# A change to a kernel

A Trainium2 kernel in raw Bass. Each change is traced through the code before it is run; then its result is given, and at the end why.

## The inputs

From the reference program:

~~~python
kernel_name = 'mk_lm_tower_d1_tok_ids256_r4_29c906'
~~~

The reference program's inputs, by name, type and shape:

~~~text
x: int32 [8, 512]
L0_tok_token_emb: float32 [8000, 64]
L0_tok_instr_emb: float32 [1024, 64]
L0_tok_arg_emb: float32 [1024, 64]
L0_tok_gamma: float32 [64]
L0_tok_beta: float32 [64]
L0_attn_Wcq: float32 [64, 96]
L0_attn_q_norm_w: float32 [96]
L0_attn_Wq_nope: float32 [96, 512]
L0_attn_Wq_rope: float32 [96, 1024]
L0_attn_Wckv: float32 [64, 32]
L0_attn_kv_norm_w: float32 [32]
L0_attn_Wk_nope: float32 [32, 512]
L0_attn_Wv: float32 [32, 512]
L0_attn_Wk_rope: float32 [64, 64]
L0_attn_W_imp: float32 [64, 1]
L0_attn_Wsel_k: float32 [64, 1536]
L0_attn_Wsel_v: float32 [64, 512]
L0_attn_Wwin_k: float32 [64, 1536]
L0_attn_Wwin_v: float32 [64, 512]
L0_attn_Wgate: float32 [64, 3]
L0_attn_Wproj: float32 [512, 64]
L0_ffn_router_w: float32 [8, 64]
L0_ffn_w1: float32 [8, 64, 64]
L0_ffn_b1: float32 [8, 64]
L0_ffn_w2: float32 [8, 64, 64]
L0_ffn_b2: float32 [8, 64]
~~~

## The kernel

This version passes the check below. Parts that the changes do not touch are left out, as marked.

~~~python
import concourse.bass as bass
from concourse import mybir
from contextlib import ExitStack
B, T, C = 8, 512, 64
P = 128
NT = T // P
TILES = B * NT
NH, NOPE, ROPE, VD = 16, 32, 64, 32
HD = NOPE + ROPE
CQ, CKV = 96, 32
KEEP = 128
QW = NOPE + ROPE + NOPE
LAT = CQ + CKV + ROPE
LATP = LAT + NOPE
NE = 8
NEXT_ID = 5
NEG = -3.0e38
PARTS = [(0, 4), (4, 6), (6, B)]
PARTS_FFN = [(0, 5), (5, B)]
PSCALE = 2.0 ** 15
K_ID, K_MASK, K_COS, K_SIN, K_IOTA, K_TRI, K_END = 0, 128, 384, 704, 1024, 1152, 1216
ARGS = ["x", "L0_tok_token_emb", "L0_tok_instr_emb", "L0_tok_arg_emb", "L0_tok_gamma", "L0_tok_beta",
# ... lines 23 to 26 left out
def tower(nc, d, out):
    fp32, bf16, fp16, i32 = mybir.dt.float32, mybir.dt.bfloat16, mybir.dt.float16, mybir.dt.int32
    ALU, ACT, AX = mybir.AluOpType, mybir.ActivationFunctionType, mybir.AxisListType
    ds = bass.ds
    ctx = ExitStack()
    with ctx:
        def sb(name, shape, dt=fp32):
            return ctx.enter_context(nc.sbuf_tensor(name, shape, dt))
        def ps(name, shape):
            return ctx.enter_context(nc.psum_tensor(name, shape, fp32))
        def sem(name):
            return ctx.enter_context(nc.semaphore(name))
        cst = sb("cst", [P, K_END])
        ident = cst[:, K_ID:K_ID + P]
# ... lines 41 to 109 left out
        kk = [sb(f"kk{i}", [P, 5, P]) for i in range(2)]
        work = big[:].rearrange("p a n -> p (a n)")
        NPR, NRT, NOB = 7 * P, 2 * 5 * ROPE, NT * 3 * VD
        pr = [work[:, i * NPR:(i + 1) * NPR] for i in range(2)]
        pT = [work[:, (2 + i) * NPR:(3 + i) * NPR].bitcast(fp16).rearrange("p (c n) -> p c n", c=2) for i in range(2)]
# ... lines 115 to 118 left out
        qT = [sb(f"qT{i}", [P, T]) for i in range(2)]
        kwT = [sb(f"kwT{i}", [P, T]) for i in range(2)]
        ksT = [sb(f"ksT{i}", [P, KEEP]) for i in range(2)]
# ... lines 122 to 136 left out
        S = [ps(f"S{i}", [P, 1024]) for i in range(2)]
        PT = ps("PT", [P, 1024])
        O = ps("O", [P, 512])
        X = ps("X", [P, 512])
        s = {n: sem(n) for n in [
            "ld_x", "ld_cst", "ld_w", "ld_wimp", "gathered0", "gathered1", "gathered2", "kconst",
            "dve_chain", "pool_chain", "act_chain", "pe_chain",
            "pos_ready", "posT", "idx_ready", "emb_summed", "var_ready", "std_ready", "xn_ready",
            "xnT_psum", "xnT_sb", "lat_psum", "lat_sb", "lat_rsqrt", "lat_done", "imp_sb", "imp_psum", "rank_ready", "rank_psum", "rank_sb",
            "gsum_psum", "gexp_in", "gexp_out", "wq_scaled", "wT_psum", "wT_sb", "wabs_psum", "wabs_sb",
            "phaseA", "zero_rows", "wrow_ready", "wbound_psum", "wv_scaled", "wqk_split", "x_low", "x_rows", "x_sel", "ones_col",
            "ld_lat", "ld_rank", "ld_xnT", "onehot_ready", "k1_moved",
            "v_psum", "v_act", "v_dve", "v_high", "v_split",
            "scores_ready", "max_ready", "probs_ready", "pT_psum", "pT_hi", "pT_sb", "pv_done", "comb_done",
            "coef_chain", "osum_part", "osum_done",
            "x_ready", "x_evac", "rope_tmp", "rope_q", "rope_k",
            "oT_psum", "oT_act", "oT_dve", "attn_psum", "h_done",
            "t2_psum", "t2_sb", "rl_psum", "rexp_in", "rexp_out", "comb_ready", "pairsel_ready", "cT_psum", "cT_sb",
            "ffn_h", "ffn_gelu", "ffn_cb", "ffn_hs", "ffn_y", "ffn_yT", "ffn_back", "ffn_out1", "ffn_out", "stored"]}
        block = ctx.enter_context(nc.Block())
        class Chain:
            def __init__(self, eng, name):
                self.eng, self.sem, self.n = eng, s[name], 0
            def link(self, ins):
                ins.then_inc(self.sem, 1)
                self.n += 1
                self.eng.wait_ge(self.sem, self.n)
        VBANK = [S[0][:, 0:512], S[0][:, 512:1024], S[1][:, 0:512], S[1][:, 512:1024]]
        TBANK = [X[0:C, :], S[0][0:C, 0:512]]
        LEAD = ["cq", "k1", "qp0", "qp1", "sel", "kp0", "kp1", "qT0", "kT0", "sT0", "qT1"]
        NX = (NH - 2) * 5 + 2 + len(LEAD)
        def x_index(p, kind):
            return 5 * p + ["sT", "kT", "qp", "kp", "qT"].index(kind)
        def x_lead(kind):
            return LEAD.index(kind) - len(LEAD)
        def xbase(b):
            return b * NX + len(LEAD)
        def kblocks(t):
            return (t + 1) * P, KEEP, (P if t == 0 else 2 * P)
        @block.sync
        def _(sp):
            def ld(dst, src, name):
                sp.dma_start(dst, src).then_inc(s[name], 16)
# ... lines 180 to 215 left out
            def load_latents(b):
                sp.dma_start(lat_b[:], lat_all[:, ds(b * NT, NT), :]).then_inc(s["ld_lat"], 16)
                sp.dma_start(xn_b[:], xn_all[:, ds(b * NT * C, NT * C)].rearrange("p (t c) -> p t c", t=NT)).then_inc(s["ld_lat"], 16)
            def load_ranks(b):
                sp.dma_start(rank_b[:], rankT[:, ds(b, 1), :].rearrange("p a t -> p (a t)")).then_inc(s["ld_rank"], 16)
            def load_rows(b):
                sp.dma_start(xnT_b[0:C], xnT_all[0:C, ds(b * T, T)]).then_inc(s["ld_xnT"], 16)
# ... lines 223 to 226 left out
            with sp.Fori(0, B - 1) as b:
                sp.wait_ge(s["x_ready"], xbase(b) + x_lead("sel") + 1)
                load_latents(b + 1)
                load_ranks(b + 1)
                sp.wait_ge(s["x_ready"], xbase(b) + x_index(NH - 3, "kp") + 1)
                load_rows(b + 1)
            out_v = out.rearrange("b (t p) c -> b p t c", p=P)
# ... lines 234 to 239 left out
        def _(g):
# ... lines 241 to 244 left out
            for i in range(2):
                g.memset(kk[i][:, :, 0:NOPE], 0.0).then_inc(s["kconst"], 1)
            g.memset(lat_all[:, :, LAT:LATP], 0.0).then_inc(s["kconst"], 1)
            for i in range(2):
# ... lines 249 to 253 left out
            for b in range(B):
                for t in range(NT):
                    for a in range(3):
                        r = (b * NT + t) * C
                        g.indirect_dma_start(
                            out=big[:, a, r:r + C], out_offset=None, in_=tables[a],
                            in_offset=bass.IndirectOffsetOnAxis(ap=idx[:, a, t, b:b + 1], axis=0),
                        ).then_inc(s[f"gathered{[b_lo <= b < b_hi for b_lo, b_hi in PARTS].index(True)}"], 16)
            kr = lat_all[:, :, CQ + CKV:LAT].rearrange("p (b t) r -> p b t r", b=B)
            hf, hb = ROPE // 2, B // 2
# ... lines 264 to 277 left out
            for lo, hi, f in ((0, CQ, st[:, 2, 0:TILES]), (CQ, P, st[:, 2, TILES:])):
                g.tensor_tensor(lat_all[:, :, lo:hi], lat_all[:, :, lo:hi],
                                f.unsqueeze(2).to_broadcast([P, TILES, hi - lo]), ALU.mult).then_inc(s["lat_done"], 1)
            def rope(src, tmp, done, tiles, base_tmp):
                v = src[:, 0:tiles, NOPE:HD]
                g.tensor_tensor(tmp[:, 0, 0:tiles, :], v, cos5[:, 0:tiles, :], ALU.mult)
                g.tensor_tensor(tmp[:, 1, 0:tiles, :], v, sin5[:, 0:tiles, :], ALU.mult).then_inc(s["rope_tmp"], 1)
                g.wait_ge(s["rope_tmp"], base_tmp)
                hf = ROPE // 2
                g.tensor_tensor(src[:, 0:tiles, NOPE:NOPE + hf], tmp[:, 0, 0:tiles, 0:hf], tmp[:, 1, 0:tiles, hf:ROPE], ALU.subtract)
                g.tensor_tensor(src[:, 0:tiles, NOPE + hf:HD], tmp[:, 0, 0:tiles, hf:ROPE], tmp[:, 1, 0:tiles, 0:hf], ALU.add).then_inc(done, 1)
            def rope_q(par, b, hh, x):
                g.wait_ge(s["x_evac"], x + 2)
                rope(qs[par], rt[0], s["rope_q"], NT, b * (2 * NH) + hh * 2 + 1)
            def rope_k(par, b, hh, x):
                g.wait_ge(s["x_evac"], x + 2)
                rope(kk[par], rt[1], s["rope_k"], 5, b * (2 * NH) + hh * 2 + 2)
            def branch_sum(par, b, hh):
                g.wait_ge(s["comb_done"], b * NH + hh + 2)
                g.wait_ge(s["osum_done"], b * NH + hh + 2)
                g.tensor_tensor(osum[:], obr[par][:, :, 0, :], obr[par][:, :, 1, :], ALU.add).then_inc(s["osum_part"], 1)
                g.wait_ge(s["osum_part"], b * NH + hh + 1)
                g.tensor_tensor(o_b[:, :, ds(hh * VD, VD)], osum[:], obr[par][:, :, 2, :], ALU.add).then_inc(s["osum_done"], 1)
            def split_values(par, b, hh):
                V = vall[:, :, ds(hh * VD, VD)]
                g.tensor_copy(vh[par][:, 0, :, 0:VD], V).then_inc(s["v_high"], 1)
                g.wait_ge(s["v_high"], b * NH + hh + 1)
                g.nop(nofuse=True)
                g.tensor_tensor(vh[par][:, 1, :, 0:VD], V, vh[par][:, 0, :, 0:VD], ALU.subtract).then_inc(s["v_split"], 1)
            def split_first(b):
                g.wait_ge(s["v_act"], b * 5 + 5)
                g.wait_ge(s["v_dve"], b * 4 + 4)
                g.nop(nofuse=True)
                split_values(0, b, 0)
            rope_q(0, 0, 0, xbase(0) + x_lead("qp0"))
            rope_k(0, 0, 0, xbase(0) + x_lead("kp0"))
            rope_q(1, 0, 1, xbase(0) + x_lead("qp1"))
            rope_k(1, 0, 1, xbase(0) + x_lead("kp1"))
            split_first(0)
            def heads(b):
                with g.Fori(0, NH // 2 - 1) as hp:
                    for par in range(2):
                        split_values(1 - par, b, hp * 2 + (par + 1))
                        rope_q(par, b, hp * 2 + (par + 2), xbase(b) + hp * 10 + x_index(par, "qp"))
                        rope_k(par, b, hp * 2 + (par + 2), xbase(b) + hp * 10 + x_index(par, "kp"))
                        branch_sum(par, b, hp * 2 + par)
            with g.Fori(0, B - 1) as b:
                heads(b)
                split_values(1, b, NH - 1)
                branch_sum(0, b, NH - 2)
                rope_q(0, b + 1, 0, xbase(b + 1) + x_lead("qp0"))
                rope_k(0, b + 1, 0, xbase(b + 1) + x_lead("kp0"))
                rope_q(1, b + 1, 1, xbase(b + 1) + x_lead("qp1"))
                branch_sum(1, b, NH - 1)
                rope_k(1, b + 1, 1, xbase(b + 1) + x_lead("kp1"))
                split_first(b + 1)
            heads(B - 1)
            split_values(1, B - 1, NH - 1)
            branch_sum(0, B - 1, NH - 2)
            branch_sum(1, B - 1, NH - 1)
        @block.scalar
        def _(act):
            def copy(dst, src):
                return nc.scalar.activation(dst, src, ACT.Copy)
            act.sem_inc(s["x_evac"], 1)
            act.sem_inc(s["probs_ready"], 2)
            k = 0
            for b_lo, b_hi in PARTS:
                n = (b_hi - b_lo) * NT
                for _i in range(2):
                    k += 1
                    act.wait_ge(s["var_ready"], k)
                    nc.scalar.activation(st[:, 1, 0:n], st[:, 0, 0:n], ACT.Sqrt).then_inc(s["std_ready"], 1)
                for b in range(b_lo, b_hi):
                    act.wait_ge(s["xnT_psum"], b + 1)
                    copy(xnT_all[0:C, b * T:(b + 1) * T], TBANK[b % 2]).then_inc(s["xnT_sb"], 1)
                for b in range(b_lo, b_hi):
                    for k2 in range(2):
                        act.wait_ge(s["lat_psum"], 2 * b + k2 + 1)
                        src = [S[1], PT][b % 2][:, 512 * k2:512 * k2 + 2 * (LAT + 3)].rearrange("p (t c) -> p t c", t=2)
                        n = b * NT + 2 * k2
                        for t in range(2):
                            row = (n + t) // NT if (n + t) // NT < 7 else 8
                            sq = vall[:, row, (n + t) % NT * P:(n + t) % NT * P + P]
                            nc.scalar.activation(sq[:, 0:CQ], src[:, t, 0:CQ], ACT.Square, accum_out=st[:, 5, n + t:n + t + 1])
                            nc.scalar.activation(sq[:, CQ:P], src[:, t, CQ:P], ACT.Square,
                                                 accum_out=st[:, 5, TILES + n + t:TILES + n + t + 1])
                        copy(gl_all[:, n:n + 2, :], src[:, :, LAT:LAT + 3])
                        copy(lat_all[:, n:n + 2, 0:LAT], src[:, :, 0:LAT]).then_inc(s["lat_sb"], 1)
            act.wait_ge(s["var_ready"], 2 * len(PARTS) + 1)
            nc.scalar.activation(st[:, 1, :], st[:, 0, :], ACT.Sqrt).then_inc(s["std_ready"], 1)
            act.wait_ge(s["gexp_in"], 1)
            nc.scalar.activation(gate_all[:], gate_all[:], ACT.Exp).then_inc(s["gexp_out"], 1)
            def evac(dst, src, x):
                act.wait_ge(s["x_ready"], x + 1)
                copy(dst, src).then_inc(s["x_evac"], 1)
            def evac_q(par, x):
                act.wait_ge(s["x_ready"], x + 1)
                nc.scalar.activation(qs[par][:], X[:, 0:512].rearrange("p (t q) -> p t q", t=NT), ACT.Copy,
                                     scale=qkinv[:, 0:1]).then_inc(s["x_evac"], 1)
            def evac_k(par, x):
                act.wait_ge(s["x_ready"], x + 1)
                nc.scalar.activation(kk[par][:, :, NOPE:P], X[:, 0:5 * HD].rearrange("p (t q) -> p t q", t=5), ACT.Copy,
                                     scale=qkinv[:, 1:2]).then_inc(s["x_evac"], 1)
            def probs(u, t, b, U):
                n1, n2, n3 = kblocks(t)
                par = u % 2
                act.wait_ge(s["max_ready"], U + 1)
                act.wait_ge(s["pT_psum"], U + 1)
                for k, (lo, n) in enumerate(((0, n1), (4 * P, n2), (5 * P, n3))):
                    last = nc.scalar.activation(pr[par][:, lo:lo + n], S[par][:, lo:lo + n], ACT.Exp,
                                                bias=negm[par][:, k:k + 1], scale=-1.0)
                last.then_inc(s["probs_ready"], 1)
            def take_hi(u, t, U):
                par = u % 2
                n1, n2, n3 = kblocks(t)
                act.wait_ge(s["pT_psum"], U + 3)
                act.wait_ge(s["pv_done"], U + 1)
                for lo, n in ((0, n1), (4 * P, P + n3)):
                    nc.scalar.activation(pT[par][:, 0, lo:lo + n], PT[:, lo:lo + n], ACT.Copy, scale=PSCALE).then_inc(s["pT_hi"], 1)
            def turn(b, U, xb, p, last, nxt=None):
                for t in range(NT):
                    u = p * NT + t
                    if t == 0 and last < 2:
                        evac(ksT[1 - p][:], X[:, 0:KEEP], xb + x_index(0, "sT"))
                        evac(kwT[1 - p][:], X[:, 0:T], xb + x_index(0, "kT"))
                    if t == 1 and last < 1:
                        evac_q(p, xb + x_index(0, "qp"))
                    if t == 2 and last < 1:
                        evac_k(p, xb + x_index(0, "kp"))
                    if t == 3 and last < 1:
                        evac(qT[p][:], X[:, 0:T], xb + x_index(0, "qT"))
                    if nxt is not None and last in (1, 2):
                        lead(LEAD[:7], (t - 1 if last == 1 else t + 3), nxt)
                    if last < 2 or t < 3:
                        take_hi(u + 1, (t + 1) % NT, U + t + 1)
                    if nxt is not None and last == 2 and t >= 2:
                        if t == 2:
                            act.wait_ge(s["v_split"], b * NH + NH)
                        value(b + 1, (t - 2) * 2)
                    if last < 2 or t < 1:
                        probs(u + 3, (t + 3) % NT, b, U + t + 3)
            def value(b, i):
                act.wait_ge(s["v_psum"], b * 9 + i + 1)
                copy(vall[:, i, :], VBANK[i % 4]).then_inc(s["v_act"], 1)
            def lead(kinds, i, nxt):
                if not 0 <= i < len(kinds):
                    return
                kind = kinds[i]
                x = nxt + LEAD.index(kind)
                if kind == "cq":
                    evac(cqT[0:CQ, 0, :], X[0:CQ, 0:T], x)
                elif kind == "k1":
                    evac(k1n[:], X[:, 0:T], x)
                elif kind == "sel":
                    evac(selxT[0:C], X[0:C, 0:KEEP], x)
                elif kind[:2] == "qp":
                    evac_q(int(kind[2]), x)
                elif kind[:2] == "kp":
                    evac_k(int(kind[2]), x)
            def behind(b, nxt, U, first):
                def attended(c):
                    act.wait_ge(s["oT_psum"], (b - 1) * 4 + c + 1)
                    copy(oT[:, c, :], PT[:, 0:512]).then_inc(s["oT_act"], 1)
                evac(qT[0][:], X[:, 0:T], nxt + LEAD.index("qT0"))
                value(b, 4)
                evac(kwT[0][:], X[:, 0:T], nxt + LEAD.index("kT0"))
                value(b, 6)
                evac(ksT[0][:], X[:, 0:KEEP], nxt + LEAD.index("sT0"))
                value(b, 8)
                evac(qT[1][:], X[:, 0:T], nxt + LEAD.index("qT1"))
                if not first:
                    attended(0)
                probs(0, 0, b, U)
                if not first:
                    attended(2)
                probs(1, 1, b, U + 1)
                take_hi(0, 0, U)
                probs(2, 2, b, U + 2)
            for i in range(7):
                lead(LEAD, i, 0)
            value(0, 0)
            value(0, 2)
            behind(0, 0, 0, True)
            def heads(b):
                with act.Fori(0, NH // 2 - 1) as hp:
                    for p in range(2):
                        turn(b, b * (NH * NT) + hp * 8 + p * NT, xbase(b) + hp * 10 + p * 5, p, 0)
            def last_heads(b, nxt):
                for p in range(2):
                    turn(b, b * (NH * NT) + (NH - 2 + p) * NT, xbase(b) + (NH - 2 + p) * 5, p, 1 + p, nxt)
            with act.Fori(0, B - 1) as b:
                heads(b)
                nxt = xbase(b + 1) - len(LEAD)
                last_heads(b, nxt)
                behind(b + 1, nxt, (b + 1) * (NH * NT), False)
            heads(B - 1)
            last_heads(B - 1, None)
            for c in range(0, 4, 2):
                act.wait_ge(s["oT_psum"], (B - 1) * 4 + c + 1)
                copy(oT[:, c, :], PT[:, 0:512]).then_inc(s["oT_act"], 1)
            for b in range(B):
                for i, (b_lo, b_hi) in enumerate(PARTS_FFN):
                    if b == (0, 2)[i]:
                        act.wait_ge(s["var_ready"], 2 * len(PARTS) + 2 + i)
                        n = (b_hi - b_lo) * NT
                        nc.scalar.activation(st[:, 1, 0:n], st[:, 0, 0:n], ACT.Sqrt).then_inc(s["std_ready"], 1)
                act.wait_ge(s["t2_psum"], b + 1)
                copy(xnT_all[0:C, b * T:(b + 1) * T], TBANK[b % 2])
                copy(xnT_all[C:P, b * T:(b + 1) * T], TBANK[b % 2]).then_inc(s["t2_sb"], 1)
            act.wait_ge(s["rexp_in"], 1)
            nc.scalar.activation(scr[:, 0:TILES * NE], scr[:, 0:TILES * NE], ACT.Exp).then_inc(s["rexp_out"], 1)
            for b in range(B):
                act.wait_ge(s["cT_psum"], b + 1)
                copy(cT_all[:, b * T:(b + 1) * T], PT[0:3 * NE, (b % 2) * 512:(b % 2) * 512 + 512]).then_inc(s["cT_sb"], 1)
            def gelus(b):
                for c in range(4):
                    act.wait_ge(s["ffn_h"], b * 4 + c + 1)
                    act.wait_ge(s["ffn_hs"], b * 4 + c + 1)
                    nc.scalar.activation(hT[c], S[c // 2][:, (c % 2) * 512:(c % 2) * 512 + 512], ACT.Gelu,
                                         bias=b1[:, c:c + 1]).then_inc(s["ffn_gelu"], 1)
            def take_y(b, first):
                act.wait_ge(s["ffn_y"], b + 1)
                if not first:
                    act.wait_ge(s["ffn_back"], b)
                copy(yT, O[0:C, :]).then_inc(s["ffn_yT"], 1)
            gelus(0)
            gelus(1)
# ... lines 506 to 511 left out
        def _(dve):
            v = nc.vector
            ch = Chain(dve, "dve_chain")
            L = ch.link
# ... lines 516 to 585 left out
            def bc(ap, shape):
                return ap.to_broadcast(shape)
            def rsqrt(n, k):
                a, r, y, z = (st[:, i, 0:n] for i in (0, 1, 2, 3))
                dve.wait_ge(s["std_ready"], k)
                L(v.reciprocal(y, r))
                L(v.tensor_tensor(z, y, y, ALU.mult))
                L(v.tensor_tensor(z, z, a, ALU.mult))
                L(v.tensor_scalar(z, z, -0.5, 1.5, ALU.mult, ALU.add))
                L(v.tensor_tensor(y, y, z, ALU.mult))
# ... lines 596 to 619 left out
            def latent_factors():
                dve.wait_ge(s["lat_sb"], 2 * B)
                v.tensor_scalar(st[:, 0, 0:TILES], st[:, 5, 0:TILES], 1.0 / CQ, 1e-6, ALU.mult, ALU.add)
                v.tensor_scalar(st[:, 0, TILES:], st[:, 5, TILES:], 1.0 / CKV, 1e-6, ALU.mult, ALU.add).then_inc(s["var_ready"], 1)
                rsqrt(2 * TILES, 2 * len(PARTS) + 1)
                dve.sem_inc(s["lat_rsqrt"], 1)
            def gates_in():
                dve.wait_ge(s["gsum_psum"], 1)
                L(v.tensor_reduce(gate_all[:], O[:, 0:TILES * 3].rearrange("p (b t g) -> p b g t", b=B, t=NT), op=ALU.add, axis=AX.X))
                L(v.tensor_reduce(st[:, 4, 0:B], gate_all[:], op=ALU.max, axis=AX.X))
                L(v.tensor_tensor(gate_all[:], gate_all[:], bc(st[:, 4, 0:B].unsqueeze(2), [P, B, 3]), ALU.subtract))
                v.tensor_scalar(gate_all[:], gate_all[:], 1.0 / T, None, ALU.mult).then_inc(s["gexp_in"], 1)
            def gates_out():
                dve.wait_ge(s["gexp_out"], 1)
                L(v.tensor_reduce(st[:, 4, 0:B], gate_all[:], op=ALU.add, axis=AX.X))
                L(v.reciprocal(st[:, 5, 0:B], st[:, 4, 0:B]))
                L(v.tensor_scalar(st[:, 5, 0:B], st[:, 5, 0:B], vscale[:, 0:1], None, ALU.mult))
                L(v.tensor_tensor(gate_all[:], gate_all[:], bc(st[:, 5, 0:B].unsqueeze(2), [P, B, 3]), ALU.mult))
            def low_cq(x):
                dve.wait_ge(s["x_evac"], x + 2)
                v.scalar_tensor_tensor(cqT[0:CQ, 1, :], X[0:CQ, 0:T], 1.0, cqT[0:CQ, 0, :], ALU.mult, ALU.subtract).then_inc(s["x_low"], 1)
            def split_rows(b):
                dve.wait_ge(s["ld_xnT"], b * 16 + 16)
                v.tensor_copy(xh[0:C], xnT_b[0:C]).then_inc(s["x_rows"], 1)
                dve.wait_ge(s["x_rows"], b * 2 + 1)
                v.tensor_tensor(xh[C:P], xnT_b[0:C], xh[0:C], ALU.subtract).then_inc(s["x_rows"], 1)
            def split_selected(b, x):
                dve.wait_ge(s["x_evac"], x + 2)
                v.tensor_copy(selh[0:C], selxT[0:C]).then_inc(s["x_sel"], 1)
                dve.wait_ge(s["x_sel"], b * 2 + 1)
                v.tensor_tensor(selh[C:P], selxT[0:C], selh[0:C], ALU.subtract).then_inc(s["x_sel"], 1)
# ... lines 651 to 672 left out
            def maxima(u, t, U):
                par = u % 2
                n1, n2, n3 = kblocks(t)
                dve.wait_ge(s["scores_ready"], U + 1)
                dve.nop(nofuse=True)
                for k, (lo, n, m) in enumerate(((0, n1, mask_c[:, T - n1:T]), (4 * P, n2, mask_c[:, 0:n2]),
                                                (5 * P, n3, mask_w[:, 2 * P - n3:2 * P]))):
                    z = S[par][:, lo:lo + n]
                    last = v.tensor_tensor_reduce(out=z, in0=z, in1=m, scale=-1.0, scalar=3.0e38, op0=ALU.add, op1=ALU.min,
                                                  accum_out=negm[par][:, k:k + 1])
                last.then_inc(s["max_ready"], 1)
            def take_lo(u, t, U):
                par = u % 2
                n1, n2, n3 = kblocks(t)
                for k, (lo, n) in enumerate(((0, n1), (4 * P, P + n3))):
                    dve.wait_ge(s["pT_hi"], 2 * U + k + 1)
                    last = v.scalar_tensor_tensor(pT[par][:, 1, lo:lo + n], PT[:, lo:lo + n], PSCALE, pT[par][:, 0, lo:lo + n],
                                                  ALU.mult, ALU.subtract)
                last.then_inc(s["pT_sb"], 1)
            def combine(par, b, H):
                dve.wait_ge(s["pv_done"], H * NT + 6)
                o3 = O[:, 0:NT * 3 * (VD + 1)].rearrange("p (a d) -> p a d", d=VD + 1)
                v.reciprocal(rinv[:].rearrange("p t k -> p (t k)").unsqueeze(2), o3[:, :, VD:VD + 1]).then_inc(s["coef_chain"], 1)
                dve.wait_ge(s["coef_chain"], H * 2 + 1)
                v.tensor_tensor(coef[:], rinv[:], bc(gate_all[:, ds(b, 1), :], [P, NT, 3]), ALU.mult).then_inc(s["coef_chain"], 1)
                dve.wait_ge(s["coef_chain"], H * 2 + 2)
                dve.wait_ge(s["osum_done"], H + 1)
                v.tensor_tensor(obr[par][:].rearrange("p t k d -> p (t k) d"),
                                o3[:, :, 0:VD],
                                bc(coef[:].rearrange("p t k -> p (t k)").unsqueeze(2), [P, NT * 3, VD]),
                                ALU.mult).then_inc(s["comb_done"], 1)
            def value(b, i):
                dve.wait_ge(s["v_psum"], b * 9 + i + 1)
                v.tensor_copy(vall[:, i, :], VBANK[i % 4]).then_inc(s["v_dve"], 1)
            def turn(b, H, p, last, nxt=None):
                U = H * NT
                for t in range(NT):
                    u = p * NT + t
                    if nxt is not None and last == 1 and t == 1:
                        low_cq(nxt + LEAD.index("cq"))
                    if nxt is not None and last == 1 and t == 3:
                        split_rows(b + 1)
                    if nxt is not None and last == 2 and t == 2:
                        split_selected(b + 1, nxt + LEAD.index("sel"))
                    if last < 2 or t < 1:
                        maxima(u + 3, (t + 3) % NT, U + t + 3)
                    if last < 2 or t < 3:
                        take_lo(u + 1, (t + 1) % NT, U + t + 1)
                    if nxt is not None and last == 2 and t >= 2:
                        if t == 2:
                            dve.wait_ge(s["v_split"], H + 1)
                        value(b + 1, (t - 2) * 2 + 1)
                combine(p, b, H)
            def mark_selected(b):
                dve.wait_ge(s["ld_rank"], b * 16 + 16)
                v.tensor_tensor(onehot[:], bc(iota_row.unsqueeze(1), [P, NT, KEEP]),
                                bc(rank_b[:].unsqueeze(2), [P, NT, KEEP]), ALU.is_equal).then_inc(s["onehot_ready"], 1)
            def attended(b, c):
                dve.wait_ge(s["oT_psum"], b * 4 + c + 1)
                v.tensor_copy(oT[:, c, :], PT[:, 512:1024]).then_inc(s["oT_dve"], 1)
            def residual(b):
                dve.wait_ge(s["attn_psum"], b + 1)
                hb = h_all[:, ds(b * (NT * C), NT * C)]
                v.tensor_tensor(hb, O[:, 0:NT * C], hb, ALU.add).then_inc(s["h_done"], 1)
            def behind(b, U, first):
                dve.wait_ge(s["x_evac"], xbase(b) + x_lead("k1") + 2)
                v.tensor_copy(k1T[:], k1n[:]).then_inc(s["k1_moved"], 1)
                value(b, 5)
                value(b, 7)
                if not first:
                    attended(b - 1, 1)
                maxima(0, 0, U)
                if not first:
                    attended(b - 1, 3)
                maxima(1, 1, U + 1)
                if not first:
                    residual(b - 1)
                maxima(2, 2, U + 2)
                take_lo(0, 0, U)
# ... lines 752 to 757 left out
            def heads(b):
                with dve.Fori(0, NH // 2 - 1) as hp:
                    turn(b, b * NH + hp * 2, 0, 0)
                    turn(b, b * NH + hp * 2 + 1, 1, 0)
# ... lines 762 to 775 left out
            for i, (b_lo, b_hi) in enumerate(PARTS_FFN):
                layernorm(xn_all, h_all, 2 * len(PARTS) + 2 + i, b_lo * NT, b_hi * NT).then_inc(s["xn_ready"], 1)
            n = TILES * NE
            e3 = scr[:, 0:n].rearrange("p (n e) -> p n e", e=NE)
# ... lines 780 to 821 left out
            def expert_scale(b):
                for c in range(4):
                    dve.wait_ge(s["ffn_cb"], b * 4 + c + 1)
                    dve.wait_ge(s["ffn_gelu"], b * 4 + c + 1)
                    v.tensor_tensor(hs[c], hT[c], PT[:, (c % 2) * 512:(c % 2) * 512 + 512], ALU.mult).then_inc(s["ffn_hs"], 1)
            def finish(b, y):
                dve.wait_ge(s["ffn_back"], b + 1)
                v.tensor_tensor(y, X[:, 0:NT * C], xn_all[:, ds(b * (NT * C), NT * C)], ALU.add).then_inc(s["ffn_out1"], 1)
                dve.wait_ge(s["ffn_out1"], b + 1)
                hb = h_all[:, ds(b * (NT * C), NT * C)]
                v.tensor_tensor(hb, y, hb, ALU.add).then_inc(s["ffn_out"], 1)
# ... lines 833 to 838 left out
        def _(pe):
# ... lines 840 to 861 left out
            pe.wait_ge(s["wrow_ready"], 1)
            mm(PT[:, 0:3], ones[:], wrow[:, 7:10], start=True, stop=True).then_inc(s["wbound_psum"], 1)
            def transposes(name, sb_name, b_lo=0, b_hi=B, behind_evac=None):
                for b in range(b_lo, b_hi):
                    if b >= 2:
                        pe.wait_ge(s[sb_name], b - 1)
                    for t in range(NT):
                        n_ = (b * NT + t) * C
                        last = tp(TBANK[b % 2][:, t * P:(t + 1) * P], xn_all[:, n_:n_ + C], ident)
                    last.then_inc(s[name], 1)
                    if behind_evac is not None and b >= 1:
                        pe.wait_ge(s[sb_name], b)
                        behind_evac(b - 1)
# ... lines 875 to 895 left out
            mm(O[:, 0:TILES * 3], ones[:], gl_all[:].rearrange("p n g -> p (n g)"), start=True, stop=True).then_inc(s["gsum_psum"], 1)
            def x_wait(x):
                pe.wait_ge(s["x_evac"], x + 1)
            def q_proj(h, x):
                x_wait(x)
                pe.nop(nofuse=True)
                for t in range(NT):
                    for c, a in ((0, 0), (0, 1), (1, 0)):
                        last = mm(X[:, t * QW:(t + 1) * QW], cqT[:, c, t * P:(t + 1) * P],
                                  wqh[:, a].rearrange("c h q -> c (h q)")[:, ds(h * QW, QW)], start=(c + a == 0), stop=(c == 1))
                last.then_inc(s["x_ready"], 1)
            def k_proj(h, x):
                x_wait(x)
                pe.nop(nofuse=True)
                for t in range(NT):
                    for a in range(2):
                        mm(X[:, t * HD:(t + 1) * HD], xh[:, t * P:(t + 1) * P],
                           wkw[:, a].rearrange("c h q -> c (h q)")[:, ds(h * HD, HD)], start=(a == 0), stop=(a == 1))
                for a in range(2):
                    last = mm(X[:, NT * HD:5 * HD], selh[:], wks[:, a].rearrange("c h q -> c (h q)")[:, ds(h * HD, HD)],
                              start=(a == 0), stop=(a == 1))
                last.then_inc(s["x_ready"], 1)
            def q_turn(par, x, H):
                x_wait(x)
                pe.wait_ge(s["rope_q"], H + 1)
                for t in range(NT):
                    last = tp(X[:, t * P:(t + 1) * P], qs[par][:, t, :], ident)
                last.then_inc(s["x_ready"], 1)
            def k_turn(par, x, H):
                x_wait(x)
                pe.wait_ge(s["rope_k"], H + 1)
                for t in range(NT):
                    last = tp(X[:, t * P:(t + 1) * P], kk[par][:, t, :], ident)
                last.then_inc(s["x_ready"], 1)
            def s_turn(par, x, H):
                x_wait(x)
                pe.wait_ge(s["rope_k"], H + 1)
                tp(X[:, 0:P], kk[par][:, 4, :], ident).then_inc(s["x_ready"], 1)
            def lead(kind, b, nxt):
                x = nxt + LEAD.index(kind)
                if kind == "cq":
                    x_wait(x)
                    pe.wait_ge(s["ld_lat"], b * 32 + 32)
                    for t in range(NT):
                        last = tp(X[0:CQ, t * P:(t + 1) * P], lat_b[:, t, 0:CQ], ident)
                    last.then_inc(s["x_ready"], 1)
                elif kind == "k1":
                    x_wait(x)
                    pe.wait_ge(s["x_low"], b + 1)
                    for t in range(NT):
                        last = tp(X[:, t * P:(t + 1) * P], lat_b[:, t, CQ:LATP], ident)
                    last.then_inc(s["x_ready"], 1)
                elif kind == "sel":
                    x_wait(x)
                    pe.wait_ge(s["onehot_ready"], b + 1)
                    for t in range(NT):
                        last = mm(X[0:C, 0:KEEP], xn_b[:, t, :], onehot[:, t, :], start=(t == 0), stop=(t == NT - 1))
                    last.then_inc(s["x_ready"], 1)
                elif kind[:2] == "qp":
                    q_proj(int(kind[2]), x)
                elif kind[:2] == "kp":
                    pe.wait_ge(s["ld_xnT"], b * 16 + 16)
                    pe.wait_ge(s["x_rows"], b * 2 + 2)
                    pe.wait_ge(s["x_sel"], b * 2 + 2)
                    k_proj(int(kind[2]), x)
            def scores(u, t, par, U):
                pe.wait_ge(s["probs_ready"], U + 1)
                z = S[u % 2]
                n1, n2, n3 = kblocks(t)
                q = qT[par][:, t * P:(t + 1) * P]
                mm(z[:, 0:n1], q, k1T[:, 0:n1], start=True, stop=True)
                mm(z[:, 4 * P:5 * P], q, ksT[par][:], start=True, stop=True)
                mm(z[:, 5 * P:5 * P + n3], q, kwT[par][:, (t + 1) * P - n3:(t + 1) * P], start=True, stop=True).then_inc(s["scores_ready"], 1)
            def turn_probs(u, t, U):
                pe.wait_ge(s["probs_ready"], U + 3)
                pe.wait_ge(s["pT_sb"], U + 1)
                n1, n2, n3 = kblocks(t)
                src = pr[u % 2]
                for lo in list(range(0, n1, P)) + list(range(4 * P, 5 * P + n3, P)):
                    last = tp(PT[:, lo:lo + P], src[:, lo:lo + P], ident)
                last.then_inc(s["pT_psum"], 1)
            def values(u, t, p, U, first):
                pe.wait_ge(s["pT_sb"], U + 2)
                if t == 0:
                    pe.wait_ge(s["comb_done"], first + 1)
                    pe.wait_ge(s["v_split"], first + 1)
                w = pT[u % 2]
                for k, (blocks, v0) in enumerate((([0, 1, 2, 3][:t + 1], 0), ([4], 8),
                                                  ([5] if t == 0 else [5, 6], 4 + max(t - 1, 0)))):
                    o = O[:, (t * 3 + k) * (VD + 1):(t * 3 + k + 1) * (VD + 1)]
                    parts = [(i, c, a) for i in range(len(blocks)) for c, a in ((0, 0), (0, 1), (1, 0))]
                    for j, (i, c, a) in enumerate(parts):
                        last = mm(o, w[:, c, blocks[i] * P:(blocks[i] + 1) * P],
                                  vh[p][:, a, v0 + i, :],
                                  start=(j == 0), stop=(j == len(parts) - 1))
                last.then_inc(s["pv_done"], 1)
            def turn(h, H, xb, p, last, b=None, nxt=None):
                U = H * NT
                for t in range(NT):
                    u = p * NT + t
                    if last < 2 and t == 0:
                        s_turn(1 - p, xb + x_index(0, "sT"), H + 1)
                    if last < 1 and t == 1:
                        q_proj(h + 2, xb + x_index(0, "qp"))
                    if last < 1 and t == 2:
                        k_proj(h + 2, xb + x_index(0, "kp"))
                    if last < 1 and t == 3:
                        q_turn(p, xb + x_index(0, "qT"), H + 2)
                    i = t - 1 if last == 1 else t + 3
                    if nxt is not None and 0 <= i < 7:
                        lead(LEAD[i], b, nxt)
                    if last < 2 or t < 1:
                        if t == 1:
                            pe.wait_ge(s["x_evac"], xb + x_index(0, "kT") + 2)
                        scores(u + 3, (t + 3) % NT, p if t < 1 else 1 - p, U + t + 3)
                    if last < 2 and t == 0:
                        k_turn(1 - p, xb + x_index(0, "kT"), H + 1)
                    if last < 2 or t < 3:
                        turn_probs(u + 1, (t + 1) % NT, U + t + 1)
                    if nxt is not None and last == 2 and t >= 2:
                        value(b, (t - 2) * 2)
                        value(b, (t - 2) * 2 + 1)
                    values(u, t, p, U + t, H)
            def value(b, i):
                if i >= 4 and i % 2 == 0:
                    pe.wait_ge(s["v_act"], b * 5 + (i - 4) // 2 + 1)
                if i >= 4 and i % 2 == 1:
                    pe.wait_ge(s["v_dve"], b * 4 + (i - 5) // 2 + 1)
                if i < 4:
                    lhs, rhs = k1n[:, i * P:(i + 1) * P], wv[:]
                elif i < 8:
                    lhs, rhs = xnT_b[:, (i - 4) * P:(i - 3) * P], wvw[:]
                else:
                    lhs, rhs = selxT[:], wvs[:]
                mm(VBANK[i % 4], lhs, rhs, start=True, stop=True).then_inc(s["v_psum"], 1)
            def behind(b, nxt, H, first):
                def attended(c):
                    if c >= 2:
                        pe.wait_ge(s[["oT_act", "oT_dve"][c % 2]], (b - 1) * 2 + 1)
                    for t in range(NT):
                        last = tp(PT[:, (c % 2) * 512 + t * P:(c % 2) * 512 + (t + 1) * P], o_b[:, t, c * P:(c + 1) * P], ident)
                    last.then_inc(s["oT_psum"], 1)
                q_turn(0, nxt + LEAD.index("qT0"), H)
                value(b, 4)
                value(b, 5)
                k_turn(0, nxt + LEAD.index("kT0"), H)
                value(b, 6)
                value(b, 7)
                s_turn(0, nxt + LEAD.index("sT0"), H)
                value(b, 8)
                q_turn(1, nxt + LEAD.index("qT1"), H + 1)
                if not first:
                    pe.wait_ge(s["osum_done"], H + 2)
                    pe.wait_ge(s["pT_sb"], H * NT + 1)
                    attended(0)
                    attended(1)
                pe.wait_ge(s["v_act"], b * 5 + 5)
                pe.wait_ge(s["v_dve"], b * 4 + 4)
                pe.wait_ge(s["k1_moved"], b + 1)
                pe.wait_ge(s["x_evac"], nxt + LEAD.index("sT0") + 2)
                scores(0, 0, 0, H * NT)
                if not first:
                    attended(2)
                    attended(3)
                scores(1, 1, 0, H * NT + 1)
                if not first:
                    project(b - 1, H)
                scores(2, 2, 0, H * NT + 2)
                turn_probs(0, 0, H * NT)
            def project(b, H):
                pe.wait_ge(s["comb_done"], H + 1)
                pe.wait_ge(s["oT_act"], b * 2 + 2)
                pe.wait_ge(s["oT_dve"], b * 2 + 2)
                for t in range(NT):
                    for c in range(4):
                        last = mm(O[:, t * C:(t + 1) * C], oT[:, c, t * P:(t + 1) * P], wproj[:, c, :], start=(c == 0), stop=(c == 3))
                last.then_inc(s["attn_psum"], 1)
            def heads(b):
                with pe.Fori(0, NH // 2 - 1) as hp:
                    for p in range(2):
                        turn(hp * 2 + p, b * NH + hp * 2 + p, xbase(b) + hp * 10 + p * 5, p, 0)
            pe.wait_ge(s["wqk_split"], 2)
            for kind in LEAD[:4]:
                lead(kind, 0, 0)
            pe.wait_ge(s["rank_ready"], 1)
            for t in range(NT):
                last = tp(S[0][:, t * B:(t + 1) * B], rankm[:, t * P:(t + 1) * P], cst[0:B, 0:B])
            last.then_inc(s["rank_psum"], 1)
            for kind in LEAD[4:7]:
                lead(kind, 0, 0)
            pe.wait_ge(s["wv_scaled"], 3)
            pe.wait_ge(s["ones_col"], 4)
            for i in range(4):
                value(0, i)
            behind(0, 0, 0, True)
            with pe.Fori(0, B - 1) as b:
                heads(b)
                nxt = xbase(b + 1) - len(LEAD)
                for p in range(2):
                    turn(NH - 2 + p, b * NH + (NH - 2 + p), xbase(b) + (NH - 2 + p) * 5, p, 1 + p, b + 1, nxt)
                behind(b + 1, nxt, (b + 1) * NH, False)
                pe.wait_ge(s["h_done"], b + 1)
            heads(B - 1)
            for p in range(2):
                turn(NH - 2 + p, B * NH - 2 + p, xbase(B - 1) + (NH - 2 + p) * 5, p, 1 + p)
            pe.wait_ge(s["osum_done"], B * NH + 2)
            pe.wait_ge(s["pT_sb"], B * NH * NT + 1)
            for c in range(4):
                if c >= 2:
                    pe.wait_ge(s[["oT_act", "oT_dve"][c % 2]], (B - 1) * 2 + 1)
                for t in range(NT):
                    last = tp(PT[:, (c % 2) * 512 + t * P:(c % 2) * 512 + (t + 1) * P], o_b[:, t, c * P:(c + 1) * P], ident)
                last.then_inc(s["oT_psum"], 1)
            project(B - 1, B * NH)
            pe.wait_ge(s["h_done"], B)
            pe.wait_ge(s["x_evac"], xbase(B) - len(LEAD) + 1)
            def router(b):
                for n_ in range(b * NT, b * NT + NT):
                    last = mm(PT[:, n_ * NE:(n_ + 1) * NE], xnT_all[:, n_ * P:(n_ + 1) * P], rwT[:], start=True, stop=True)
                last.then_inc(s["rl_psum"], 1)
            for i, (b_lo, b_hi) in enumerate(PARTS_FFN):
                pe.wait_ge(s["xn_ready"], len(PARTS) + 1 + i)
                transposes("t2_psum", "t2_sb", b_lo, b_hi, router)
            pe.wait_ge(s["t2_sb"], B)
            router(B - 1)
            def hidden(b, waits=True, between=None):
                for c in range(4):
                    if waits:
                        pe.wait_ge(s["ffn_gelu"], b * 4 + (c - 3))
                        pe.nop(nofuse=True)
                    half = slice((c % 2) * C, (c % 2) * C + C)
                    mm(S[c // 2][:, (c % 2) * 512:(c % 2) * 512 + 512], w1[half, c // 2].rearrange("i e o -> i (e o)"),
                       xnT_all[half, b * T:(b + 1) * T], start=True, stop=True).then_inc(s["ffn_h"], 1)
                    if c == 1 and between is not None:
                        between()
            def weights(b, c):
                pe.wait_ge(s["ffn_hs"], b * 4 + c + 3)
                pe.nop(nofuse=True)
                mm(PT[:, (c % 2) * 512:(c % 2) * 512 + 512], pairsel[:, c, :], cT_all[:, ds(b * T, T)],
                   start=True, stop=True).then_inc(s["ffn_cb"], 1)
            def outputs(b, first, more=True):
                if not first:
                    pe.wait_ge(s["ffn_yT"], b)
# ... lines 1139 to 1141 left out
                for c in range(4):
# ... lines 1143 to 1146 left out
                    if more:
                        weights(b + 1, c)
            def back(b, first=False):
                pe.wait_ge(s["ffn_yT"], b + 1)
                if not first:
                    pe.wait_ge(s["ffn_out1"], b)
                pe.nop(nofuse=True)
                for t in range(NT):
                    last = tp(X[:, t * C:(t + 1) * C], yT[:, t * P:(t + 1) * P], cst[0:C, 0:C])
                last.then_inc(s["ffn_back"], 1)
# ... lines 1157 to 1179 left out
N_W = 33
def _constants():
# ... lines 1182 to 1195 left out
    pos = np.tile(np.arange(T, dtype=np.float32), (B, 1))
# ... lines 1197 to 1200 left out
def kernel(**inputs):
# ... lines 1202 to 1211 left out
    for name, a in given.items():
        arrays[f"in_{name}_dram"] = a
        aps[name] = nc.dram_tensor(f"in_{name}_dram", a.shape, _mybir.dt.from_np(a.dtype), kind="ExternalInput").ap()
    out = nc.dram_tensor("out_0_dram", (B, T, C), _mybir.dt.float32, kind="ExternalOutput").ap()
# ... lines 1216 to 1219 left out
~~~

## The check

Each version is built for the chip and then run in the instruction-level simulator with its race detector on. The run must end, and the outputs must be finite and agree with the reference within bounds. A version can fail by a data race, a semaphore race, a deadlock, NaN or inf, wrong values, a read of memory that it has not written, or a refusal by the build. The simulator fills memory that was never written with NaN and refuses most reads of bytes that still belong to an earlier tile.

## Change 1, to the kernel above

~~~diff
--- before.py
+++ after.py
@@ -162,11 +162,12 @@
                 self.n += 1
                 self.eng.wait_ge(self.sem, self.n)
         VBANK = [S[0][:, 0:512], S[0][:, 512:1024], S[1][:, 0:512], S[1][:, 512:1024]]
+        ZT = PT[:, 7 * P:8 * P]
         TBANK = [X[0:C, :], S[0][0:C, 0:512]]
         LEAD = ["cq", "k1", "qp0", "qp1", "sel", "kp0", "kp1", "qT0", "kT0", "sT0", "qT1"]
-        NX = (NH - 2) * 5 + 2 + len(LEAD)
+        NX = (NH - 2) * 4 + 1 + len(LEAD)
         def x_index(p, kind):
-            return 5 * p + ["sT", "kT", "qp", "kp", "qT"].index(kind)
+            return 4 * p + ["kT", "qp", "kp", "qT"].index(kind)
         def x_lead(kind):
             return LEAD.index(kind) - len(LEAD)
         def xbase(b):
@@ -318,8 +319,8 @@
                 with g.Fori(0, NH // 2 - 1) as hp:
                     for par in range(2):
                         split_values(1 - par, b, hp * 2 + (par + 1))
-                        rope_q(par, b, hp * 2 + (par + 2), xbase(b) + hp * 10 + x_index(par, "qp"))
-                        rope_k(par, b, hp * 2 + (par + 2), xbase(b) + hp * 10 + x_index(par, "kp"))
+                        rope_q(par, b, hp * 2 + (par + 2), xbase(b) + hp * 8 + x_index(par, "qp"))
+                        rope_k(par, b, hp * 2 + (par + 2), xbase(b) + hp * 8 + x_index(par, "kp"))
                         branch_sum(par, b, hp * 2 + par)
             with g.Fori(0, B - 1) as b:
                 heads(b)
@@ -388,18 +389,20 @@
                     last = nc.scalar.activation(pr[par][:, lo:lo + n], S[par][:, lo:lo + n], ACT.Exp,
                                                 bias=negm[par][:, k:k + 1], scale=-1.0)
                 last.then_inc(s["probs_ready"], 1)
-            def take_hi(u, t, U):
+            def take_hi(u, t, U, keys=None):
                 par = u % 2
                 n1, n2, n3 = kblocks(t)
                 act.wait_ge(s["pT_psum"], U + 3)
                 act.wait_ge(s["pv_done"], U + 1)
                 for lo, n in ((0, n1), (4 * P, P + n3)):
-                    nc.scalar.activation(pT[par][:, 0, lo:lo + n], PT[:, lo:lo + n], ACT.Copy, scale=PSCALE).then_inc(s["pT_hi"], 1)
+                    last = nc.scalar.activation(pT[par][:, 0, lo:lo + n], PT[:, lo:lo + n], ACT.Copy, scale=PSCALE)
+                    if lo > 0 and keys is not None:
+                        last = copy(keys, ZT)
+                    last.then_inc(s["pT_hi"], 1)
             def turn(b, U, xb, p, last, nxt=None):
                 for t in range(NT):
                     u = p * NT + t
                     if t == 0 and last < 2:
-                        evac(ksT[1 - p][:], X[:, 0:KEEP], xb + x_index(0, "sT"))
                         evac(kwT[1 - p][:], X[:, 0:T], xb + x_index(0, "kT"))
                     if t == 1 and last < 1:
                         evac_q(p, xb + x_index(0, "qp"))
@@ -410,7 +413,7 @@
                     if nxt is not None and last in (1, 2):
                         lead(LEAD[:7], (t - 1 if last == 1 else t + 3), nxt)
                     if last < 2 or t < 3:
-                        take_hi(u + 1, (t + 1) % NT, U + t + 1)
+                        take_hi(u + 1, (t + 1) % NT, U + t + 1, ksT[1 - p][:] if t == 0 and last < 2 else None)
                     if nxt is not None and last == 2 and t >= 2:
                         if t == 2:
                             act.wait_ge(s["v_split"], b * NH + NH)
@@ -462,10 +465,10 @@
             def heads(b):
                 with act.Fori(0, NH // 2 - 1) as hp:
                     for p in range(2):
-                        turn(b, b * (NH * NT) + hp * 8 + p * NT, xbase(b) + hp * 10 + p * 5, p, 0)
+                        turn(b, b * (NH * NT) + hp * 8 + p * NT, xbase(b) + hp * 8 + p * 4, p, 0)
             def last_heads(b, nxt):
                 for p in range(2):
-                    turn(b, b * (NH * NT) + (NH - 2 + p) * NT, xbase(b) + (NH - 2 + p) * 5, p, 1 + p, nxt)
+                    turn(b, b * (NH * NT) + (NH - 2 + p) * NT, xbase(b) + (NH - 2 + p) * 4, p, 1 + p, nxt)
             with act.Fori(0, B - 1) as b:
                 heads(b)
                 nxt = xbase(b + 1) - len(LEAD)
@@ -966,11 +969,13 @@
                 mm(z[:, 0:n1], q, k1T[:, 0:n1], start=True, stop=True)
                 mm(z[:, 4 * P:5 * P], q, ksT[par][:], start=True, stop=True)
                 mm(z[:, 5 * P:5 * P + n3], q, kwT[par][:, (t + 1) * P - n3:(t + 1) * P], start=True, stop=True).then_inc(s["scores_ready"], 1)
-            def turn_probs(u, t, U):
+            def turn_probs(u, t, U, keys=None):
                 pe.wait_ge(s["probs_ready"], U + 3)
                 pe.wait_ge(s["pT_sb"], U + 1)
                 n1, n2, n3 = kblocks(t)
                 src = pr[u % 2]
+                if keys is not None:
+                    tp(ZT, kk[keys][:, 4, :], ident)
                 for lo in list(range(0, n1, P)) + list(range(4 * P, 5 * P + n3, P)):
                     last = tp(PT[:, lo:lo + P], src[:, lo:lo + P], ident)
                 last.then_inc(s["pT_psum"], 1)
@@ -994,7 +999,7 @@
                 for t in range(NT):
                     u = p * NT + t
                     if last < 2 and t == 0:
-                        s_turn(1 - p, xb + x_index(0, "sT"), H + 1)
+                        k_turn(1 - p, xb + x_index(0, "kT"), H + 1)
                     if last < 1 and t == 1:
                         q_proj(h + 2, xb + x_index(0, "qp"))
                     if last < 1 and t == 2:
@@ -1007,11 +1012,10 @@
                     if last < 2 or t < 1:
                         if t == 1:
                             pe.wait_ge(s["x_evac"], xb + x_index(0, "kT") + 2)
+                            pe.wait_ge(s["pT_hi"], 2 * U + 4)
                         scores(u + 3, (t + 3) % NT, p if t < 1 else 1 - p, U + t + 3)
-                    if last < 2 and t == 0:
-                        k_turn(1 - p, xb + x_index(0, "kT"), H + 1)
                     if last < 2 or t < 3:
-                        turn_probs(u + 1, (t + 1) % NT, U + t + 1)
+                        turn_probs(u + 1, (t + 1) % NT, U + t + 1, 1 - p if t == 0 and last < 2 else None)
                     if nxt is not None and last == 2 and t >= 2:
                         value(b, (t - 2) * 2)
                         value(b, (t - 2) * 2 + 1)
@@ -1073,7 +1077,7 @@
             def heads(b):
                 with pe.Fori(0, NH // 2 - 1) as hp:
                     for p in range(2):
-                        turn(hp * 2 + p, b * NH + hp * 2 + p, xbase(b) + hp * 10 + p * 5, p, 0)
+                        turn(hp * 2 + p, b * NH + hp * 2 + p, xbase(b) + hp * 8 + p * 4, p, 0)
             pe.wait_ge(s["wqk_split"], 2)
             for kind in LEAD[:4]:
                 lead(kind, 0, 0)
@@ -1092,12 +1096,12 @@
                 heads(b)
                 nxt = xbase(b + 1) - len(LEAD)
                 for p in range(2):
-                    turn(NH - 2 + p, b * NH + (NH - 2 + p), xbase(b) + (NH - 2 + p) * 5, p, 1 + p, b + 1, nxt)
+                    turn(NH - 2 + p, b * NH + (NH - 2 + p), xbase(b) + (NH - 2 + p) * 4, p, 1 + p, b + 1, nxt)
                 behind(b + 1, nxt, (b + 1) * NH, False)
                 pe.wait_ge(s["h_done"], b + 1)
             heads(B - 1)
             for p in range(2):
-                turn(NH - 2 + p, B * NH - 2 + p, xbase(B - 1) + (NH - 2 + p) * 5, p, 1 + p)
+                turn(NH - 2 + p, B * NH - 2 + p, xbase(B - 1) + (NH - 2 + p) * 4, p, 1 + p)
             pe.wait_ge(s["osum_done"], B * NH + 2)
             pe.wait_ge(s["pT_sb"], B * NH * NT + 1)
             for c in range(4):
~~~

### Trace

**Step 1. The hunks, in order.**
- Names: adds `ZT = PT[:, 7 * P:8 * P]`, columns 896 to 1023, in the second bank of PT. `NX` goes from 14*5+2+11 = 83 to 14*4+1+11 = 68. `x_index` drops "sT" and uses stride 4.
- GpSimd heads: stride `hp * 10` becomes `hp * 8`.
- `take_hi`: takes `keys`; after the second PT read it may copy ZT to `keys`, and the second `pT_hi` increment moves to that copy.
- ScalarE `turn`: removes the X evacuation into `ksT[1 - p]`; passes that buffer to `take_hi` at t = 0 when last < 2.
- ScalarE heads and `last_heads`: strides 8 and 4.
- `turn_probs`: takes `keys`; adds a transpose of `kk[keys][:, 4, :]` into ZT.
- TensorE `turn`: `s_turn` is replaced by `k_turn` at the top of t = 0, the later `k_turn` is removed, a `pT_hi >= 2U+4` wait is added at t = 1, and `keys` is passed.
- TensorE heads and tails: strides 8 and 4.

**Step 2. Do the X counts agree everywhere?**
A batch starts with 11 leads, so `xbase(0)` = 11. Turn 0 uses kT 11, qp 12, kp 13, qT 14; turn 1 starts at 15. Turn 13 uses 11+52 to 11+55 = 63 to 66. Turn 14 (last = 1) issues only kT at 67. The next batch's `nxt` is `xbase(1) - 11` = 68, its "cq". No gap.
TensorE issues kT at t = 0, qp at 1, kp at 2, qT at 3, and ScalarE evacuates in that order.
GpSimd `rope_q` at hp = 0, par = 1 uses 11+5 = 16, the qp of turn 1 (base 15). At hp = 6, par = 1 it is 11+48+5 = 64, matching turn 13.
`load_rows` waits for `x_index(13, "kp")` = 54, x = 65, turn 13's `k_proj`. The final wait is 8*68+1 = 545: 544 evacuations plus the initial `act.sem_inc(s["x_evac"], 1)`. All meet.
Of the printed lines, none still names "sT" in `x_index`; "sT0" is a LEAD entry and remains.

**Step 3. Is ZT free of the probability columns?**
At t = 1, 2 and 3, `n3` = 256, so transposes write blocks 512, 640 and 768, ending at 896. ZT starts there. For t = 1 (the one with keys) the first bank uses 0 to 255. `take_lo` reads 512 to 895. The output is [128, 128] fp32 within one bank, and the source is a [128, 128] fp32 slice of kk used the same way by `s_turn`. ScalarE may read PSUM and write SBUF `ksT` of [P, 128]. Legal.
Does another start flag harm an accumulation? Nothing accumulates in PT across instructions; the Trainium skill (PSUM) says the flag clears bits, not data. The values matmuls go to O, another bank.

**Step 4. Can TensorE hit bank 1 of PT while another engine uses it?**
Before the ZT write stands `pe.wait_ge(s["pT_sb"], U + 1)` with the passed index U+1, so `pT_sb >= U+2`. `values` waits for U+2 after `take_lo` of U, so the semaphore starts at 1, and U+2 means `take_lo(U)` ended. That in turn waited for `pT_hi` 2U+2, so ScalarE's reads of that tile ended. Clean.
On the reading side, the second `take_lo` piece waits for `pT_hi` 2U'+2, now raised by the keys copy, so VectorE enters bank 1 only after ScalarE's ZT read. The first piece waits 2U'+1, raised after the first activation, and touches bank 0 only. ScalarE and VectorE stay in different banks.
The activation over 512 to 895 no longer increments. ScalarE's queue is strict FIFO per the Trainium skill, and the copy behind it on that same pipeline carries the increment, so `pT` is written when it fires.

**Step 5. Is `kk[1-p]` ready and still intact at the new transpose?**
`k_turn(1 - p, ..., H + 1)` waits for `rope_k >= H+2` earlier in the same t = 0, in TensorE's program order. Before overwriting, `evac_k(1-p)` of turn H+1 waits for the x_ready of a `k_proj` issued long after turn H's transpose; the Trainium skill states that matmuls complete in program order. For the tail, H = 14 reads kk[1], and "kp1" is evacuated only at t = 3 of turn 15. Closed.

**Step 6. Is `ksT[1-p]` written before it is read, and not too soon?**
Readers are `scores(U+4)` onward, at t = 1 of turn H. The new wait is `pT_hi >= 2U+4`. Each `take_hi` gives 2, from zero (`take_lo(0)` waits for 1 and 2). Tiles 0 to U+1 give 2(U+2) = 2U+4, the keys copy being the last. At U = 0 the wait is 4; at the middle turn H = 7, U = 28, it is 60, that is 30 tiles; at H = 14 of batch 0, U = 56, it is 116. Head 0's `ksT[0]` comes from "sT0" and is waited for in `behind`. Turn 15 neither writes keys nor reaches t = 1 scores.
Too soon? The previous reader of `ksT[1-p]` is `scores(U-1)` at t = 0 of turn H-1. The copy waits for `pT_psum` U+4, raised by `turn_probs(U+1)`, later on TensorE. Ordered.

**Step 7. Does moving `k_turn` ahead of `scores(U+3)` endanger `kwT`?**
That scores call at t = 0 uses index p; the evacuation writes `kwT[1-p]`, last read by `scores(U-1)` in turn H-1. The t = 1 wait for kT + 2 remains. X itself is released by `x_wait`, the evacuation of the preceding x.

**Step 8. Can the new wait form a cycle?**
ScalarE's `take_hi(U+1)` needs `pT_psum` U+4, from `turn_probs(U+1)`, and `pv_done` U+2. `combine` waiting H*NT+6 after four tiles shows an initial 2, so U+2 is met by `values(U-1)`. Both precede the wait on TensorE. ScalarE's kT evacuation before it needs `k_turn`, also earlier. `turn_probs(U+1)` needs `probs(U+1)` and `take_lo(U)`, from the preceding turn. VectorE needs `scores(U+3)` for its next maximum, issued at t = 0. No cycle.

**Step 9. Do the batch-end transposes collide with ZT?**
`attended(1)` and `attended(3)` write columns 512 to 1023. They follow `pT_sb >= H*NT+1`, so turn 14's ZT read is over. The next ZT write follows `pT_sb` U+2, after VectorE's attended copies in its order.

**Step 10. What is unseen.**
VectorE lines 651 to 672 and 762 to 775, and the definitions of `tp` and some of the initial increments, are left out; the initial values follow from printed waits.

**Step 11. Forecast.**
No fault was found. The riskiest access is TensorE's read of `ksT[1-p]`, no longer covered by `x_evac`; `pe.wait_ge(s["pT_hi"], 2 * U + 4)` closes it. A pass is expected.

Verdict before the run: it passes the check (chance of passing: 91 in 100).

### Result

The version passed the check. It also gave the right result on a Trainium2 chip.

## Why change 1 passed

A near version failed with a data race:

~~~text
PsumBankConflict: PSUM bank conflict (core 0): Activation READ(PT) and the earlier PE WRITE(PT) both use PSUM bank 5, partitions 0-31, and nothing orders them: the earlier instruction is PE instruction #193 and engine Activation is only synchronized with PE instructions through #192.
Prior Instruction I-3408 :  PE Matmult wait:S[rope_k]>=R[PE_tmp_3404] out=[dt.float32@PT_set+896:[[1024, 128], [1, 128]]] in=[dt.float32@cst_set:[[1216, 128], [1, 128]], dt.float32@kk1_set+512:[[640, 128], [1, 128]]] start_tensor_calc=True stop_tensor_calc=True is_transpose=True tile_size=(128, 128) tile_position=(0, 0)  update:S[s_ready]++1
[cut]
~~~

From that version to this one (the hunks that bear on the fault; 11 others are left out):

~~~diff
--- before.py
+++ after.py
@@ -374,7 +373,4 @@
                 act.wait_ge(s["x_ready"], x + 1)
                 copy(dst, src).then_inc(s["x_evac"], 1)
-            def evac_s(par, H):
-                act.wait_ge(s["s_ready"], H + 1)
-                copy(ksT[par][:], ZT).then_inc(s["s_evac"], 1)
             def evac_q(par, x):
                 act.wait_ge(s["x_ready"], x + 1)
@@ -400,11 +396,12 @@
                 act.wait_ge(s["pv_done"], U + 1)
                 for lo, n in ((0, n1), (4 * P, P + n3)):
-                    nc.scalar.activation(pT[par][:, 0, lo:lo + n], PT[:, lo:lo + n], ACT.Copy, scale=PSCALE).then_inc(s["pT_hi"], 1)
-            def turn(b, H, xb, p, last, nxt=None):
-                U = H * NT
+                    last = nc.scalar.activation(pT[par][:, 0, lo:lo + n], PT[:, lo:lo + n], ACT.Copy, scale=PSCALE)
+                    if lo > 0 and keys is not None:
+                        last = copy(keys, ZT)
+                    last.then_inc(s["pT_hi"], 1)
+            def turn(b, U, xb, p, last, nxt=None):
                 for t in range(NT):
                     u = p * NT + t
                     if t == 0 and last < 2:
-                        evac_s(1 - p, H + 1)
                         evac(kwT[1 - p][:], X[:, 0:T], xb + x_index(0, "kT"))
                     if t == 1 and last < 1:
@@ -935,8 +931,8 @@
                     last = tp(X[:, t * P:(t + 1) * P], kk[par][:, t, :], ident)
                 last.then_inc(s["x_ready"], 1)
-            def s_turn(par, H):
-                pe.wait_ge(s["s_evac"], H + 1)
+            def s_turn(par, x, H):
+                x_wait(x)
                 pe.wait_ge(s["rope_k"], H + 1)
-                tp(ZT, kk[par][:, 4, :], ident).then_inc(s["s_ready"], 1)
+                tp(X[:, 0:P], kk[par][:, 4, :], ident).then_inc(s["x_ready"], 1)
             def lead(kind, b, nxt):
                 x = nxt + LEAD.index(kind)
@@ -974,9 +970,11 @@
                 mm(z[:, 4 * P:5 * P], q, ksT[par][:], start=True, stop=True)
                 mm(z[:, 5 * P:5 * P + n3], q, kwT[par][:, (t + 1) * P - n3:(t + 1) * P], start=True, stop=True).then_inc(s["scores_ready"], 1)
-            def turn_probs(u, t, U):
+            def turn_probs(u, t, U, keys=None):
                 pe.wait_ge(s["probs_ready"], U + 3)
                 pe.wait_ge(s["pT_sb"], U + 1)
                 n1, n2, n3 = kblocks(t)
                 src = pr[u % 2]
+                if keys is not None:
+                    tp(ZT, kk[keys][:, 4, :], ident)
                 for lo in list(range(0, n1, P)) + list(range(4 * P, 5 * P + n3, P)):
                     last = tp(PT[:, lo:lo + P], src[:, lo:lo + P], ident)
@@ -1002,5 +1000,5 @@
                     u = p * NT + t
                     if last < 2 and t == 0:
-                        s_turn(1 - p, H + 1)
+                        k_turn(1 - p, xb + x_index(0, "kT"), H + 1)
                     if last < 1 and t == 1:
                         q_proj(h + 2, xb + x_index(0, "qp"))
@@ -1015,9 +1013,8 @@
                         if t == 1:
                             pe.wait_ge(s["x_evac"], xb + x_index(0, "kT") + 2)
+                            pe.wait_ge(s["pT_hi"], 2 * U + 4)
                         scores(u + 3, (t + 3) % NT, p if t < 1 else 1 - p, U + t + 3)
-                    if last < 2 and t == 0:
-                        k_turn(1 - p, xb + x_index(0, "kT"), H + 1)
                     if last < 2 or t < 3:
-                        turn_probs(u + 1, (t + 1) % NT, U + t + 1)
+                        turn_probs(u + 1, (t + 1) % NT, U + t + 1, 1 - p if t == 0 and last < 2 else None)
                     if nxt is not None and last == 2 and t >= 2:
                         value(b, (t - 2) * 2)
~~~

The easiest break is bank sharing. ZT is columns 896 to 1023 of PT, so it lies in PT's second bank together with columns 512 to 895, which `take_hi` and `take_lo` read. The Trainium skill (PSUM) rules that engines must be kept apart by bank and quadrant; disjoint columns do not help.

The near version's `s_turn` wrote ZT at the top of a turn after waiting only for `s_evac` and `rope_k`. The message names that write: PT+896 from `kk1`, updating `s_ready`, PE #193, with Activation synchronized only through #192. The read is likely the second PT read of `take_hi(0, 0, U)`, released by the `turn_probs` just before; the message does not print that instruction.

Here the transpose sits inside `turn_probs`, behind `pe.wait_ge(s["pT_sb"], U + 1)`. Called with index U+1, that needs `pT_sb` at U+2, so `take_lo` of tile U is over, and it had waited for both `pT_hi` increments of that tile. The ZT copy runs inside `take_hi`, before the increment that admits VectorE to the bank. TensorE's later reads of `ksT` are covered by `pe.wait_ge(s["pT_hi"], 2 * U + 4)`.

The trace in hindsight. The forecast was right. Step 4 decided it: the `pT_sb` wait at U+2 keeps the ZT write behind both readers of the bank, which is exactly the order the near version lacked. Step 4 takes ScalarE's strict FIFO as completion order for the first of two activations; the Trainium skill states the FIFO of the queue but not that order of completion, so that part is an inference, and the pass on simulator and chip agrees with it. Steps 4 and 8 infer initial semaphore values from printed waits, since some of those increments are left out; step 10 says so. The pass shows that no cycle or X-count mismatch appears in these runs.

To carry over. When a transpose is moved into spare columns of a PSUM bank that other engines read, check that its write waits for every reader of that whole bank, not only for the previous reader of those columns.
